# A change to a kernel

A Trainium2 kernel in raw Bass. Each change is traced through the code before it is run; then its result is given, and at the end why.

## The inputs

The reference program's inputs, by name, type and shape:

~~~text
L0_attn_x: float32 [4, 1024, 256]
L0_attn_W_in: float32 [1024, 256]
L0_attn_conv_w: float32 [512, 1, 3]
L0_attn_conv_b: float32 [512]
L0_attn_W_xproj: float32 [96, 512]
L0_attn_W_dt: float32 [512, 64]
L0_attn_b_dt: float32 [512]
L0_attn_A_log: float32 [16]
L0_attn_D: float32 [512]
L0_attn_W_out: float32 [256, 512]
L0_ffn_router_w: float32 [8, 256]
L0_ffn_router_b: float32 [8]
L0_ffn_expert_w: float32 [8, 256, 256]
L0_ffn_expert_b: float32 [8, 256]
L1_attn_wq: float32 [256, 1024]
L1_attn_wk: float32 [256, 1024]
L1_attn_wv: float32 [256, 1024]
L1_attn_wo: float32 [1024, 256]
L1_attn_proj: float32 [64, 64]
L1_attn_w1: float32 [256, 1024]
L1_attn_b1: float32 [1024]
L1_attn_w2: float32 [1024, 256]
L1_attn_b2: float32 [256]
L1_attn_g1: float32 [256]
L1_attn_beta1: float32 [256]
L1_attn_g2: float32 [256]
L1_attn_beta2: float32 [256]
L1_ffn_wqkv: float32 [2, 256, 1536]
L1_ffn_q_scale: float32 [2, 64]
L1_ffn_k_scale: float32 [2, 64]
L1_ffn_wo: float32 [2, 512, 256]
L1_ffn_ln_g: float32 [2, 256]
L1_ffn_ln_b: float32 [2, 256]
L1_ffn_w1: float32 [2, 256, 1364]
L1_ffn_b1: float32 [2, 1364]
L1_ffn_w2: float32 [2, 682, 256]
L1_ffn_b2: float32 [2, 256]
~~~

## The kernel

This version passes the check below. Parts that the changes do not touch are left out, as marked.

~~~python
import concourse.bass as bass
from concourse import mybir
from contextlib import ExitStack
import numpy as np
FP32 = mybir.dt.float32
BF16 = mybir.dt.bfloat16
ALU = mybir.AluOpType
ACT = mybir.ActivationFunctionType
AX = mybir.AxisListType
P = 128
B, L, D = 4, 1024, 256
T = B * L
KD = D // P
BLK = 512
TB = BLK // P
# ... lines 16 to 21 left out
E = 8
# ... lines 23 to 34 left out
class Turn:
    def __init__(self, pair, side):
        self.pair, self.side = pair, side
        self.i = pair * 2 + side
    def next(self):
        return Turn(self.pair, 1) if self.side == 0 else Turn(self.pair + 1, 0)
    def before(self):
        return Turn(self.pair, 0) if self.side else Turn(self.pair - 1, 1)
# ... lines 43 to 46 left out
    def __init__(self, sem, per=1, credit=0):
        self.sem, self.per, self.credit = sem, per, credit * per
    def at(self, i, k=None):
        return i * self.per + (self.credit + (self.per if k is None else k))
class Transfers:
    def __init__(self, sems, per=1, credit=0):
        self.sems, self.per, self.credit = sems, 16 * per, 16 * per * credit
    def at(self, turn, back=0):
        return turn.pair * self.per + (self.credit + self.per * (1 - back))
# ... lines 56 to 59 left out
        for sem in (c.sems if isinstance(c, Transfers) else [c.sem]):
# ... lines 61 to 66 left out
        self.nc, self.ctx, self.tag, self.sems, self.earlier = nc, ctx, tag, [], earlier
# ... lines 68 to 73 left out
        self.sems.extend(sem for sem, total in pending)
# ... lines 75 to 81 left out
    def counter(self, name, per=1, credit=0):
        return Counter(self.sem(name), per, credit)
    def transfer(self, name, per=1, credit=0):
        return Transfers([self.sem(f"{name}{s}") for s in range(2)], per, credit)
    def lasting_transfer(self, name, per=1, credit=0):
# ... lines 87 to 89 left out
        self.nc, self.tag, self.sems = nc, tag, []
# ... lines 91 to 93 left out
    def transfer(self, name, per=1):
        return Transfers([self.sem(f"{name}{s}") for s in range(2)], per)
    def counter(self, name, per=1):
        return Counter(self.sem(name), per)
class Weights:
# ... lines 99 to 101 left out
    def sb(self, name, shape, dt=FP32):
        return self.memory.enter_context(self.nc.sbuf_tensor(f"{self.tag}_{name}", shape, dt))
def tiles_of(rows):
    return rows.rearrange("(t p) d -> p t d", p=P)
def block_rows(stream, turn, shift=0):
# ... lines 107 to 111 left out
        last = nc.vector.bn_stats(sums[:, t, :], x[:, t, :])
# ... lines 113 to 116 left out
        last = nc.vector.bn_aggr(mv[:, t, :], sums[:, t, :])
    last.then_inc(mv_ready.sem, 1)
def rstd_of(nc, pool, mv, rstd, eps, minus_half, n, mv_ready, eps_added, rstd_ready, i):
    pool.wait_ge(mv_ready.sem, mv_ready.at(i))
    nc.gpsimd.tensor_tensor(rstd[:, 0:n], mv[:, 0:n, 1], eps[:, 0:n], ALU.add).then_inc(eps_added.sem, 1)
    pool.wait_ge(eps_added.sem, eps_added.at(i))
    nc.gpsimd.tensor_tensor(rstd[:, 0:n], rstd[:, 0:n], minus_half[:, 0:n], ALU.pow).then_inc(rstd_ready.sem, 1)
def normalise(nc, out, x, mv, rstd, n):
    for t in range(n):
        last = nc.vector.tensor_scalar(out[:, t, :], x[:, t, :], mv[:, t, 0:1], rstd[:, t:t + 1],
                                       ALU.subtract, ALU.mult)
# ... lines 128 to 131 left out
def state_space_stage(nc, tag, w, src, dst, ident, ident_src, padded, sorted_rows, memory, following):
# ... lines 133 to 135 left out
    TX = TB + 1
    SLOTS = 3
    with ExitStack() as ctx:
# ... lines 139 to 148 left out
        minus_half, minus_one, eps = s.sb("minus_half", [P, TX]), s.sb("minus_one", [P, TX]), s.sb("eps", [P, TX])
# ... lines 150 to 384 left out
        def _(act):
# ... lines 386 to 404 left out
            def hidden(k, d):
                act.wait_ge(tp_ready.sem, tp_ready.at(k, d + 1))
                nc.scalar.activation(hT[:, k % 2, d, 0:BLK], pf[d][:, :], ACT.Copy).then_inc(hT_ready.sem, 1)
# ... lines 408 to 616 left out
        def _(dve):
# ... lines 618 to 724 left out
            def after_normal():
                dve.wait_ge(half_rstd.sem, half_rstd.at(2))
                nc.vector.tensor_scalar(h_after[:, :], x_after[:, :], mv[0:1, TB, 0:1], rstd[0:1, TB:TB + 1],
                                        ALU.subtract, ALU.mult).then_inc(h0_ready.sem, 1)
# ... lines 729 to 1089 left out
class MoeStart(Start):
    def __init__(self, nc, memory, tag, w, src, sorted_rows, blocks, ident):
# ... lines 1092 to 1094 left out
        cut = [0]
        def sb(name, shape, dt=FP32):
            return memory.enter_context(nc.sbuf_tensor(f"{tag}_{name}", shape, dt))
# ... lines 1098 to 1109 left out
        self.eps = sb("eps", [P, 1])
# ... lines 1111 to 1150 left out
    def constants(self, pool):
        self.nc.gpsimd.memset(self.zeros[:, :], 0.0).then_inc(self.zeros_made.sem, 1)
        self.nc.gpsimd.memset(self.eps[:, :], EPS).then_inc(self.consts.sem, 1)
# ... lines 1154 to 1184 left out
    def deviations(self, act, k):
# ... lines 1186 to 1190 left out
        self.nc.scalar.activation(self.log_var[:, :], self.mv[:, :, 1], ACT.Ln, bias=self.eps[:, 0:1]).then_inc(self.log_ready.sem, 1)
# ... lines 1192 to 1201 left out
    def hidden(self, act, k, banks):
        act.wait_ge(self.tp_ready.sem, self.tp_ready.at(k))
        if k >= 2:
            act.wait_ge(self.routed.sem, self.routed.at(k - 2))
        for d in range(KD):
            last = self.nc.scalar.activation(self.m.hT_all[:, k % 2, d, 0:BLK], banks[d][:, :], ACT.Copy)
        last.then_inc(self.hT_ready.sem, 1)
# ... lines 1209 to 1295 left out
def moe_stage(nc, tag, dst, sorted_rows, ident, upcoming, memory, started, following, pending):
    SLOTS, AHEAD, BANKS = 12, 4, 4
    with ExitStack() as ctx:
# ... lines 1299 to 1308 left out
        tp = [s.ps(f"tp{k}", [P, BLK]) for k in range(KD)]
# ... lines 1310 to 1359 left out
        def _(act):
# ... lines 1361 to 1367 left out
            def hidden(j):
                act.wait_ge(tile_tp.sem, tile_tp.at(j))
                if j >= AHEAD:
                    act.wait_ge(tile_made.sem, tile_made.at(j - AHEAD))
                nc.scalar.activation(tile_hidden(j), tp[j % 2][:, 0:D].rearrange("p (k t) -> p k t", t=P), ACT.Copy)\
                  .then_inc(tile_hT.sem, 1)
# ... lines 1374 to 1452 left out
        def _(pe):
# ... lines 1454 to 1460 left out
            def product(j):
                at, hidden = pe.value_load(columns[0:1, j:j + 1], min_val=0, max_val=(E - 1) * D), tile_hidden(j)
# ... lines 1463 to 1495 left out
class LinMemory:
    def __init__(self, nc, memory):
        def sb(name, shape):
            return memory.enter_context(nc.sbuf_tensor(f"lin_{name}", shape, FP32))
# ... lines 1500 to 1502 left out
        self.minus_half, self.eps = sb("minus_half", [P, 1]), sb("eps", [P, 1])
# ... lines 1504 to 1510 left out
class LinStart(Start):
# ... lines 1512 to 1524 left out
        for side in range(2):
            at = side * P
            sp.dma_start(self.m.x[:, side, 0, :], self.src[at:at + P, :]).then_inc(self.x_in.sems[side], 16)
    def constants(self, pool):
# ... lines 1529 to 1533 left out
        self.nc.gpsimd.memset(m.eps[:, :], EPS).then_inc(self.consts.sem, 1)
# ... lines 1535 to 1562 left out
    def factors(self, pool, i):
# ... lines 1564 to 1567 left out
        self.nc.gpsimd.tensor_tensor(m.rstd[:, :], m.mv[:, :, 1], m.eps[:, :], ALU.add).then_inc(steps.sem, 1)
        pool.wait_ge(steps.sem, steps.at(i, 1))
        self.nc.gpsimd.tensor_tensor(m.rstd[:, :], m.rstd[:, :], m.minus_half[:, :], ALU.pow).then_inc(self.rstd_ready.sem, 1)
# ... lines 1571 to 1575 left out
        self.nc.gpsimd.tensor_tensor(m.rstd2[:, :], m.rstd2[:, :], m.eps[:, :], ALU.add).then_inc(steps.sem, 1)
        pool.wait_ge(steps.sem, steps.at(i, 4))
        self.nc.gpsimd.tensor_tensor(m.rstd2[:, :], m.rstd2[:, :], m.minus_half[:, :], ALU.pow).then_inc(self.rstd2_ready.sem, 1)
    def normal(self, dve, i):
        m = self.m
        dve.wait_ge(self.rstd_ready.sem, self.rstd_ready.at(i))
        self.nc.vector.tensor_scalar(m.h[:, i, :], m.x[:, i, 0, :], m.mv[:, 0, 0:1], m.rstd[:, 0:1],
                                     ALU.subtract, ALU.mult).then_inc(self.h_ready.sem, 1)
# ... lines 1584 to 1591 left out
    def hidden(self, dve, bank):
        dve.wait_ge(self.tp_ready.sem, self.tp_ready.at(0))
        for k in range(KD):
            last = self.nc.vector.tensor_scalar(self.m.hT[:, k, :], bank[:, k * P:(k + 1) * P], self.own.gain[:, k:k + 1],
                                                self.own.offset[:, k:k + 1], ALU.mult, ALU.add)
        last.then_inc(self.hT_ready.sem, 1)
# ... lines 1598 to 1632 left out
    def values(self, act, banks):
        for g in range(2):
            act.wait_ge(self.proj_ready.sem, self.proj_ready.at(0, 5 + g))
            self.nc.scalar.activation(self.m.v[:, 0, g * (H1 // 2):(g + 1) * (H1 // 2), 0:DH],
                                      banks[g][:, :].rearrange("p (h d) -> p h d", d=DH), ACT.Copy)
# ... lines 1638 to 1661 left out
def linear_attention_stage(nc, tag, own, src, dst, ident, upcoming, memory, scores, attnT, y, started, following, pending, earlier):
# ... lines 1663 to 1668 left out
    with ExitStack() as ctx:
# ... lines 1670 to 1675 left out
        wqk, minus_half, eps, x, sums, mv, rstd, rstd2 = m.wqk, m.minus_half, m.eps, m.x, m.sums, m.mv, m.rstd, m.rstd2
# ... lines 1677 to 1694 left out
        v_ready = s.counter("v_ready", per=2, credit=1)
# ... lines 1696 to 1701 left out
        out_ready, y_ready = s.counter("out_ready"), s.counter("y_ready", credit=2)
# ... lines 1703 to 1711 left out
        def _(sp):
# ... lines 1713 to 1722 left out
            def body(turn, before, more, more2):
# ... lines 1724 to 1731 left out
                if before:
                    sp.wait_ge(y_ready.sem, y_ready.at(turn.i - 1))
# ... lines 1734 to 1739 left out
            sp.wait_ge(y_ready.sem, y_ready.at(NT - 1))
            sp.dma_start(rows(dst, Turn(NT // 2 - 1, 1)), y[:, 1, :]).then_inc(y_out.sems[1], 16)
        @block.gpsimd
        def _(pool):
# ... lines 1744 to 1748 left out
            def front(turn):
                i = turn.i
                pool.wait_ge(mv_ready.sem, mv_ready.at(i))
                nc.gpsimd.tensor_tensor(rstd[:, :], mv[:, :, 1], eps[:, :], ALU.add).then_inc(eps_added.sem, 1)
                pool.wait_ge(eps_added.sem, eps_added.at(i, 1))
                nc.gpsimd.tensor_tensor(rstd[:, :], rstd[:, :], minus_half[:, :], ALU.pow).then_inc(rstd_ready.sem, 1)
# ... lines 1755 to 1759 left out
                nc.gpsimd.tensor_tensor(rstd2[:, :], rstd2[:, :], eps[:, :], ALU.add).then_inc(eps_added.sem, 1)
                pool.wait_ge(eps_added.sem, eps_added.at(i, 4))
                nc.gpsimd.tensor_tensor(rstd2[:, :], rstd2[:, :], minus_half[:, :], ALU.pow).then_inc(rstd2_ready.sem, 1)
# ... lines 1763 to 1769 left out
        def _(act):
# ... lines 1771 to 1778 left out
            def values(turn, g):
                act.wait_ge(proj_ready.sem, proj_ready.at(turn.i, 5 + g))
                heads = H1 // 2
                nc.scalar.activation(v[:, turn.side, g * heads:(g + 1) * heads, 0:DH],
                                                value_banks[g][:, :].rearrange("p (h d) -> p h d", d=DH), ACT.Copy).then_inc(v_ready.sem, 1)
            def body(turn, before, more, more2):
# ... lines 1785 to 1790 left out
                act.wait_ge(y_ready.sem, y_ready.at(turn.i - 1))
# ... lines 1792 to 1803 left out
        def _(dve):
# ... lines 1805 to 1809 left out
            def front(turn):
                dve.wait_ge(rstd_ready.sem, rstd_ready.at(turn.i))
                nc.vector.tensor_scalar(h[:, turn.side, :], x[:, turn.side, 0, :], mv[:, 0, 0:1],
                                                   rstd[:, 0:1], ALU.subtract, ALU.mult).then_inc(h_ready.sem, 1)
# ... lines 1814 to 1816 left out
            def hidden(turn):
                dve.wait_ge(tp_ready.sem, tp_ready.at(turn.i))
                for k in range(KD):
                    last = nc.vector.tensor_scalar(hT[:, k, :], pt[:, k * P:(k + 1) * P], gain[:, k:k + 1],
                                                   offset[:, k:k + 1], ALU.mult, ALU.add)
                last.then_inc(hT_ready.sem, 1)
# ... lines 1823 to 1835 left out
            def residual(turn):
                dve.wait_ge(kept.sem, kept.at(turn.i))
                dve.wait_ge(out_ready.sem, out_ready.at(turn.i))
                dve.wait_ge(y_out.sems[turn.side], y_out.at(turn, back=1))
                nc.vector.tensor_tensor(y[:, turn.side, :], h_keep[:, :], pt[:, 0:D], ALU.add).then_inc(y_ready.sem, 1)
# ... lines 1841 to 1890 left out
        def _(pe):
            give_turn(pe, tp_ready, proj_ready)
            def transposes(turn):
                pe.wait_ge(n_ready.sem, n_ready.at(turn.i))
                pe.wait_ge(hT_ready.sem, hT_ready.at(turn.i - 1))
                pe.wait_ge(y_ready.sem, y_ready.at(turn.i - 2))
# ... lines 1897 to 1899 left out
            def queries_keys(turn):
                pe.wait_ge(hT_ready.sem, hT_ready.at(turn.i))
                for g in range(4):
                    if g < 2:
                        pe.wait_ge(v_ready.sem, v_ready.at(turn.i - 1, 2 - g))
# ... lines 1905 to 1916 left out
            def values(turn, g):
                pe.wait_ge(phi_ready.sem, phi_ready.at(turn.i, 2 + 2 * g))
                for k in range(KD):
                    last = nc.tensor.matmul(value_banks[g][:, :], hT[:, k, :], wv[:, k, g * 512:(g + 1) * 512],
                                            start=(k == 0), stop=(k == KD - 1))
                last.then_inc(proj_ready.sem, 1)
# ... lines 1923 to 1937 left out
            def body(turn, before, more, more2):
# ... lines 1939 to 1952 left out
                else:
                    pe.wait_ge(v_ready.sem, v_ready.at(i))
                    following.transposes(pe, pa)
                pe.wait_ge(v_ready.sem, v_ready.at(i))
# ... lines 1957 to 2019 left out
        self.w, self.glu, self.ff = w, glu, HID2 if glu else FF1
# ... lines 2021 to 2036 left out
class BlockMemory:
    def __init__(self, nc, memory):
        def sb(name, shape):
            return memory.enter_context(nc.sbuf_tensor(f"block_{name}", shape, FP32))
        self.minus_half, self.eps = sb("minus_half", [P, TB]), sb("eps", [P, TB])
# ... lines 2042 to 2047 left out
        wide, yn = sb("wide", [P, 4 * TB * D]), sb("yn", [P, 2 * TB * D])
        xs, add = wide[:, 0:2 * TB * D], wide[:, 2 * TB * D:4 * TB * D]
        self.xs, self.add, self.yn = rows(xs), rows(add), rows(yn)
# ... lines 2051 to 2058 left out
        more = sb("more", [P, 3 * TB * ROW])
# ... lines 2060 to 2070 left out
class BlockStart(Start):
# ... lines 2072 to 2080 left out
        for side in range(2):
# ... lines 2082 to 2090 left out
    def constants(self, pool):
        self.nc.gpsimd.memset(self.m.minus_half[:, :], -0.5)
        self.nc.gpsimd.memset(self.m.eps[:, :], EPS).then_inc(self.consts.sem, 1)
# ... lines 2094 to 2111 left out
    def hidden(self, dve, banks):
        dve.wait_ge(self.own.loaded, self.own.total)
        dve.wait_ge(self.tp_ready.sem, self.tp_ready.at(0))
        for k in range(KD):
            self.nc.vector.tensor_scalar(self.m.hT[:, k, :], banks[k][:, :], self.own.gain[:, k:k + 1],
                                         self.own.offset[:, k:k + 1], ALU.mult, ALU.add)
def ffn_stage(nc, tag, glu, own, src, shift_src, add_src, out_flat, out_padded, norm_out, ident, upcoming,
              memory, started, following, pending, earlier):
    ff = HID2 if glu else FF1
# ... lines 2121 to 2123 left out
    with ExitStack() as ctx:
# ... lines 2125 to 2130 left out
        minus_half, eps, x = memory.minus_half, memory.eps, memory.x
# ... lines 2132 to 2136 left out
        gel = s.sb("gel", [P, 2, BLK]) if glu else None
        y, yn = memory.y, memory.yn
        tp = [s.ps(f"tp{k}", [P, BLK]) for k in range(KD)]
        up = [s.ps(f"up{k}", [P, BLK]) for k in range(4)]
# ... lines 2141 to 2150 left out
        gel_ready = s.counter("gel_ready", per=MT) if glu else None
        act_ready, act_cleared = s.counter("act_ready", per=MT, credit=1), s.counter("act_cleared")
        dn_ready = s.counter("dn_ready", per=TB, credit=1)
        res_part, res_ready = s.counter("res_part"), s.counter("res_ready")
        y_ready = s.counter("y_ready", per=TB, credit=2)
        y_out = s.lasting_transfer("y_out", per=(out_flat is not None) + (out_padded is not None and not norm_out), credit=1)
        if norm_out:
# ... lines 2158 to 2163 stand in the diff
        block = ctx.enter_context(nc.Block())
        def arrived(eng, turn):
            if started and turn.pair == 0:
                eng.wait_ge(first_in.sems[turn.side], first_in.at(turn))
            elif started:
                eng.wait_ge(x_in.sems[turn.side], x_in.at(turn, back=1))
# ... lines 2170 to 2172 left out
        def _(sp):
# ... lines 2174 to 2190 left out
            def store(turn):
                sp.wait_ge(y_ready.sem, y_ready.at(turn.i))
                if out_flat is not None:
                    sp.dma_start(flat_rows(out_flat, turn), y[:, turn.side, :, :]).then_inc(y_out.sems[turn.side], 16)
                if out_padded is not None and not norm_out:
                    sp.dma_start(block_rows(out_padded, turn), y[:, turn.side, :, :]).then_inc(y_out.sems[turn.side], 16)
                if norm_out:
                    sp.wait_ge(yn_ready.sem, yn_ready.at(turn.i))
                    sp.dma_start(block_rows(out_padded, turn), yn[:, turn.side, :, :]).then_inc(yn_out.sems[turn.side], 16)
            for pair in range(NBLK // 2 - 1):
                for side in range(2):
                    sp.wait_ge(res_ready.sem, res_ready.at(Turn(pair, side).i))
                    sp.wait_ge(n_ready.sem, n_ready.at(Turn(pair, side).i))
                    load(Turn(pair + 1, side))
                    store(Turn(pair, side))
# ... lines 2206 to 2214 left out
        def _(pool):
            give_credit(pool, y_ready, y_out)
            if norm_out:
                give_credit(pool, yn_out)
            if started:
                give_turn(pool, eps_added, rstd_ready)
            else:
                nc.gpsimd.memset(minus_half[:, :], -0.5)
                nc.gpsimd.memset(eps[:, :], EPS).then_inc(consts.sem, 1)
# ... lines 2224 to 2229 left out
            def front(turn):
                rstd_of(nc, pool, mv, rstd, eps, minus_half, TB, mv_ready, eps_added, rstd_ready, turn.i)
            def body(turn, more):
                if more and not glu:
                    front(turn.next())
                arrived(pool, turn)
                pool.wait_ge(y_ready.sem, y_ready.at(turn.i - 1))
# ... lines 2237 to 2242 left out
                    pool.wait_ge(res_part.sem, res_part.at(turn.i))
                    nc.gpsimd.tensor_tensor(res[:, :, :], res[:, :, :], add[:, turn.side, :, :], ALU.add).then_inc(res_ready.sem, 1)
                if more and glu:
                    front(turn.next())
# ... lines 2247 to 2254 stand in the diff
            turns(pool, NBLK, body)
        @block.scalar
        def _(act_eng):
            give_credit(act_eng, act_ready)
            act_eng.wait_ge(own.loaded, own.total)
            def body(turn, more):
                for m, width in enumerate(widths):
                    if glu:
                        act_eng.wait_ge(up_ready.sem, up_ready.at(turn.i, m + 1))
                        if m >= 2:
                            act_eng.wait_ge(act_ready.sem, act_ready.at(turn.i, m - 1))
                        else:
                            act_eng.wait_ge(act_ready.sem, act_ready.at(turn.i - 1, MT - 1 + m))
                        low = P // 2 if width < P else 0
                        bank = up[2 * (m % 2) + (width == P)]
                        nc.scalar.activation(gel[0:width, m % 2, :], bank[low:low + width, :],
                                             ACT.Gelu, bias=b1[low:low + width, 1, m:m + 1]).then_inc(gel_ready.sem, 1)
                    else:
                        act_eng.wait_ge(up_ready.sem, up_ready.at(turn.i, m + 1))
                        if m == 0:
                            act_eng.wait_ge(dn_ready.sem, dn_ready.at(turn.i - 1))
                        nc.scalar.activation(act[0:width, m, :], up[m % 4][0:width, :],
                                                          ACT.Gelu, bias=b1[0:width, 0, m:m + 1]).then_inc(act_ready.sem, 1)
                    if not more and following:
                        if m == 0:
                            following.hidden(act_eng, tp)
# ... lines 2281 to 2290 stand in the diff
            give_credit(dve, hT_ready)
            if started:
                give_turn(dve, hT_ready, sums_ready, mv_ready, n_ready)
# ... lines 2294 to 2299 left out
            def hidden(turn):
                dve.wait_ge(tp_ready.sem, tp_ready.at(turn.i))
                for k in range(KD):
                    last = nc.vector.tensor_scalar(hT[:, k, :], tp[k][:, :], gain[:, k:k + 1], offset[:, k:k + 1],
                                                   ALU.mult, ALU.add)
                last.then_inc(hT_ready.sem, 1)
            def residual(turn, t):
                dve.wait_ge(dn_ready.sem, dn_ready.at(turn.i, t + 1))
                nc.vector.tensor_tensor(y[:, turn.side, t, :], res[:, t, :], dn[t % 2][:, 0:D], ALU.add).then_inc(y_ready.sem, 1)
            def gated_body(turn, more):
                for m, width in enumerate(widths):
# ... lines 2311 to 2313 left out
                    nc.vector.scalar_tensor_tensor(
                        act[0:width, m, :], up[2 * (m % 2)][0:width, :], b1[0:width, 0, m:m + 1],
                        gel[0:width, m % 2, :], ALU.add, ALU.mult).then_inc(act_ready.sem, 1)
                    if not more and following:
                        if m == 1:
                            following.rotate(dve, tp, 0)
                            following.rotate(dve, tp, 1)
# ... lines 2321 to 2324 left out
                        elif m == 4:
                            following.keys(dve, tp)
# ... lines 2327 to 2329 left out
                dve.wait_ge(y_out.sems[turn.side], y_out.at(turn, back=1))
                residual(turn, 0)
                if more:
                    normal(turn.next())
                residual(turn, 1)
                residual(turn, 2)
# ... lines 2336 to 2341 stand in the diff
                    normal(turn.next())
                    hidden(turn.next())
                elif following:
                    following.rotate(dve, tp, 0)
                    following.rotate(dve, tp, 1)
                    following.square_sums(dve)
                    following.unit_keys(dve)
                    following.keys(dve, tp)
                dve.wait_ge(res_ready.sem, res_ready.at(turn.i))
# ... lines 2351 to 2357 stand in the diff
                    dve.wait_ge(yn_out.sems[turn.side], yn_out.at(turn, back=1))
                    normalise(nc, yn[:, turn.side, :, :], y[:, turn.side, :, :], ymv, yrstd, TB).then_inc(yn_ready.sem, 1)
            dve.wait_ge(own.loaded, own.total)
            if not started:
                statistics(Turn(0, 0))
                normal(Turn(0, 0))
                hidden(Turn(0, 0))
            if widths[-1] < P:
                dve.wait_ge(act_cleared.sem, act_cleared.at(0))
            turns(dve, NBLK, gated_body if glu else plain_body)
        @block.tensor
        def _(pe):
# ... lines 2370 to 2372 left out
            def transposes(turn):
                pe.wait_ge(n_ready.sem, n_ready.at(turn.i))
                pe.wait_ge(hT_ready.sem, hT_ready.at(turn.i - 1))
                for k in range(KD):
                    for t in range(TB):
                        last = nc.tensor.transpose(tp[k][:, t * P:(t + 1) * P], n[:, t, k * P:(k + 1) * P], ident)
                last.then_inc(tp_ready.sem, 1)
            def body(turn, more):
                pe.wait_ge(hT_ready.sem, hT_ready.at(turn.i))
                for m, width in enumerate(widths):
                    depth = 2 if glu else 4
# ... lines 2384 to 2387 left out
                    for g in range(1 + (glu and width == P)):
                        bank = up[2 * (m % 2) + g] if glu else up[m % 4]
                        at = g * full + m * P if width == P else (1 + glu) * full
# ... lines 2391 to 2393 left out
                    last.then_inc(up_ready.sem, 1)
                    if not more and following:
                        if m == 0:
                            following.transposes(pe, tp)
# ... lines 2398 to 2409 stand in the diff
                for t in range(TB):
                    if more and glu and t == TB - 1:
                        transposes(turn.next())
                    if t >= 2:
                        pe.wait_ge(y_ready.sem, y_ready.at(turn.i, t - 1))
                    else:
                        pe.wait_ge(y_ready.sem, y_ready.at(turn.i - 1, TB - 1 + t))
                    for m in range(MT):
                        if t == 0 and m == MT - 1:
                            pe.wait_ge(act_ready.sem, act_ready.at(turn.i))
# ... lines 2420 to 2425 stand in the diff
            turns(pe, NBLK, body)
    return [(t.sems[side], t.total(NBLK // 2)) for t in ([y_out, yn_out] if norm_out else [y_out]) for side in range(2)], s.sems
class WindowConstants(Weights):
    def __init__(self, nc, memory, tag, w):
# ... lines 2430 to 2448 left out
        for at, vec in ((0, "q_scale"), (1, "k_scale")):
# ... lines 2450 to 2455 left out
class WindowMemory:
    def __init__(self, nc, memory, blocks):
        def sb(name, shape):
            return memory.enter_context(nc.sbuf_tensor(f"tile_{name}", shape, FP32))
        self.minus_half, self.ss_kept = sb("minus_half", [P, 2, H2]), sb("ss_kept", [P, 2, H2])
# ... lines 2461 to 2470 left out
class WindowStart(Start):
    def __init__(self, nc, tag, own, src, memory, ident):
        super().__init__(nc, tag)
        self.own, self.src, self.m, self.ident = own, src, memory, ident
        self.x_in, self.res_in = self.transfer("x_in", per=3), self.transfer("res_in")
        self.zeroed, self.table_ready = self.counter("zeroed"), self.counter("table_ready")
        self.tp_ready, self.hT_ready = self.counter("tp_ready"), self.counter("hT_ready")
        self.proj_ready, self.sq_ready = self.counter("proj_ready", per=3), self.counter("sq_ready", per=2)
# ... lines 2479 to 2485 stand in the diff
            sp.dma_start(self.m.xs[:, side, 0:D // 2], self.src[at + 1:at + 1 + P, 0:D // 2]).then_inc(arrived, 16)
            sp.dma_start(self.m.xs[:, side, D // 2:D], self.src[at:at + P, D // 2:D]).then_inc(arrived, 16)
            sp.dma_start(self.m.raw[:, side, :], self.own.w["tables"][at:at + P, :]).then_inc(arrived, 16)
            sp.dma_start(self.m.x[:, side, :], self.src[at + 1:at + 1 + P, :]).then_inc(self.res_in.sems[side], 16)
    def constants(self, pool):
        self.nc.gpsimd.memset(self.m.kT[:, :, :, :], 0.0)
        self.nc.gpsimd.memset(self.m.v[:, :, :, :], 0.0)
        self.nc.gpsimd.memset(self.m.minus_half[:, :, :], -0.5).then_inc(self.zeroed.sem, 1)
# ... lines 2494 to 2496 left out
        for side in range(2):
# ... lines 2498 to 2506 left out
    def hidden(self, act, banks):
        act.wait_ge(self.tp_ready.sem, self.tp_ready.at(0))
        self.nc.scalar.activation(self.m.hT[:, :, :], banks[0][:, 0:KD * P].rearrange("p (k t) -> p k t", t=P),
                                  ACT.Copy).then_inc(self.hT_ready.sem, 1)
    def project(self, pe, banks, g):
        if g == 0:
            pe.wait_ge(self.hT_ready.sem, self.hT_ready.at(0))
        elif g == 2:
            pe.wait_ge(self.rot_ready.sem, self.rot_ready.at(0, 1))
            pe.wait_ge(self.sq_ready.sem, self.sq_ready.at(0, 1))
        for k in range(KD):
            last = self.nc.tensor.matmul(banks[1 if g != 1 else 0][:, :], self.m.hT[:, k, :],
                                         self.own.wqkv[:, k, g * INNER:(g + 1) * INNER], start=(k == 0), stop=(k == KD - 1))
        last.then_inc(self.proj_ready.sem, 1)
    def rotate(self, dve, banks, j):
# ... lines 2522 to 2533 left out
        last.then_inc(self.rot_ready.sem, 1)
    def square(self, act, banks, j):
        act.wait_ge(self.rot_ready.sem, self.rot_ready.at(0, j + 1))
        self.nc.scalar.activation(self.m.squares[:, j, :], banks[1 - j][:, :], ACT.Square).then_inc(self.sq_ready.sem, 1)
    def square_sums(self, dve):
        dve.wait_ge(self.sq_ready.sem, self.sq_ready.at(0))
        self.nc.vector.tensor_reduce(self.m.ss[:, :, :], self.m.squares[:, :, :].rearrange("p j (h d) -> p j h d", d=DH),
                                     AX.X, ALU.add).then_inc(self.ss_ready.sem, 1)
    def rotation(self, pool):
        m = self.m
        for j in range(2):
            pool.wait_ge(self.rot_ready.sem, self.rot_ready.at(0, j + 1))
# ... lines 2546 to 2550 left out
        for j in (1, 0):
            last = self.nc.gpsimd.tensor_tensor(m.rn[:, 0, j, :], m.ss_kept[:, j, :], m.minus_half[:, j, :], ALU.pow)
            if j:
                last.then_inc(self.rn_ready.sem, 1)
    def values(self, act, banks):
        act.wait_ge(self.zeroed.sem, self.zeroed.at(0))
        act.wait_ge(self.proj_ready.sem, self.proj_ready.at(0))
        self.nc.scalar.activation(self.m.v[:, 0, :, :], banks[1][:, :].rearrange("p (h d) -> p h d", d=DH),
                                  ACT.Copy).then_inc(self.v_ready.sem, 1)
    def query_rows(self, pe, banks):
        pe.wait_ge(self.sum_ready.sem, self.sum_ready.at(0, 1))
        pe.wait_ge(self.rot_ready.sem, self.rot_ready.at(0))
# ... lines 2563 to 2571 stand in the diff
        dve.wait_ge(self.rn_ready.sem, self.rn_ready.at(0))
        dve.wait_ge(self.sum_ready.sem, self.sum_ready.at(0))
# ... lines 2574 to 2588 stand in the diff
    with ExitStack() as ctx:
        s = Scope(nc, ctx, tag, earlier)
        s.adopt(own)
        s.adopt_stores(pending)
# ... lines 2593 to 2595 left out
        minus_half, ss_kept, x, xs, raw, table = memory.minus_half, memory.ss_kept, memory.x, memory.xs, memory.raw, memory.table
# ... lines 2597 to 2613 left out
        proj_ready, sq_ready = s.counter("proj_ready", per=3), s.counter("sq_ready", per=2, credit=1)
        ss_steps, rn_ready = s.counter("ss_steps", per=2, credit=1), s.counter("rn_ready", per=2, credit=1)
        kept_ready = s.counter("kept_ready", per=2)
        rot_ready, sum_ready = s.counter("rot_ready", per=2, credit=1), s.counter("sum_ready", per=2, credit=1)
        k_unit_ready = s.counter("k_unit_ready")
        v_ready = s.counter("v_ready", credit=1)
# ... lines 2620 to 2627 left out
        out_ready, y_ready = s.counter("out_ready"), s.counter("y_ready", credit=3)
# ... lines 2629 to 2643 left out
        def _(sp):
# ... lines 2645 to 2666 left out
            def body(turn, before, more, more2):
# ... lines 2668 to 2671 left out
                if turn.i >= 2:
                    sp.wait_ge(y_ready.sem, y_ready.at(turn.i - 2))
# ... lines 2674 to 2680 left out
            for side in range(2):
                sp.wait_ge(y_ready.sem, y_ready.at(NT - 2 + side))
                store(Turn(NT // 2 - 1, side))
        @block.gpsimd
        def _(pool):
# ... lines 2686 to 2693 left out
            def rotation(turn):
                for j in range(2):
                    pool.wait_ge(rot_ready.sem, rot_ready.at(turn.i, j + 1))
                    pool.wait_ge(qkt_ready.sem, qkt_ready.at(turn.i - 1, j + 1))
                    nc.gpsimd.tensor_tensor(rotated[:, j, :], straight[:, j, :], turned[:, j, :], ALU.add).then_inc(sum_ready.sem, 1)
            def norms(turn, j):
# ... lines 2700 to 2702 left out
                nc.gpsimd.tensor_tensor(rn[:, turn.side, j, :], ss_kept[:, j, :], minus_half[:, j, :], ALU.pow).then_inc(rn_ready.sem, 1)
# ... lines 2704 to 2710 left out
            def body(turn, before, more, more2):
# ... lines 2712 to 2718 left out
                if more2:
                    front(Turn(turn.pair + 1, turn.side))
# ... lines 2721 to 2724 left out
        def _(act):
            give_credit(act, hT_ready, sq_ready, v_ready, exp_ready)
            give_turn(act, hT_ready, sq_ready, v_ready, qT_ready)
            def hidden(turn):
                act.wait_ge(tp_ready.sem, tp_ready.at(turn.i))
                nc.scalar.activation(hT[:, :, :], pt[:, 0:KD * P].rearrange("p (k t) -> p k t", t=P), ACT.Copy).then_inc(hT_ready.sem, 1)
            def square(turn, j):
                act.wait_ge(rot_ready.sem, rot_ready.at(turn.i, j + 1))
                act.wait_ge(ss_steps.sem, ss_steps.at(turn.i - 1, 2 - j))
                nc.scalar.activation(squares[:, j, :], pa[j][:, :], ACT.Square).then_inc(sq_ready.sem, 1)
            def queries(turn):
                act.wait_ge(qkt_ready.sem, qkt_ready.at(turn.i, 1))
                nc.scalar.activation(qT[:, :, :], pp[0][:, :].rearrange("p (r t) -> p r t", t=P), ACT.Copy).then_inc(qT_ready.sem, 1)
            def values(turn):
                act.wait_ge(proj_ready.sem, proj_ready.at(turn.i, 3))
                nc.scalar.activation(v_of[turn.i % 3], pa[0][:, :].rearrange("p (h d) -> p h d", d=DH),
                                                ACT.Copy).then_inc(v_ready.sem, 1)
# ... lines 2742 to 2760 left out
            def body(turn, before, more, more2):
                if before:
                    if turn.i >= 2:
                        act.wait_ge(ot_made.sem, ot_made.at(turn.i - 2))
                    values(turn)
                exps(turn, 0, 0)
                exps(turn, 0, 1)
                if more:
                    square(turn.next(), 0)
                if before:
# ... lines 2771 to 2780 stand in the diff
            hidden(Turn(0, 1))
            trailing(act, body)
            columns(Turn(NT // 2 - 1, 1), 1)
        @block.vector
        def _(dve):
            give_credit(dve, ss_steps, rot_ready, oT_ready, y_ready, y_out)
            give_turn(dve, ss_steps, rot_ready, k_unit_ready, kT_ready)
            def rotate(turn, j):
# ... lines 2789 to 2801 left out
                last.then_inc(rot_ready.sem, 1)
            def square_sums(turn, j):
                dve.wait_ge(sq_ready.sem, sq_ready.at(turn.i, j + 1))
# ... lines 2805 to 2853 left out
            def residual(turn):
                dve.wait_ge(out_ready.sem, out_ready.at(turn.i))
                dve.wait_ge(res_in.sems[turn.side], res_in.at(turn))
                dve.wait_ge(y_out.sems[turn.side], y_out.at(turn, back=1))
                nc.vector.tensor_tensor(y[:, turn.side, :], x[:, turn.side, :], pt[:, 0:D], ALU.add).then_inc(y_ready.sem, 1)
# ... lines 2859 to 2893 left out
        def _(pe):
# ... lines 2895 to 2897 left out
            def transposes(turn):
                pe.wait_ge(x_in.sems[turn.side], x_in.at(turn))
                pe.wait_ge(hT_ready.sem, hT_ready.at(turn.i - 1))
                pe.wait_ge(y_ready.sem, y_ready.at(turn.i - 4))
# ... lines 2902 to 2904 left out
            def project(turn, g):
                bank = pa[g % 2]
                pe.wait_ge(hT_ready.sem, hT_ready.at(turn.i))
                if g == 0:
                    pe.wait_ge(v_ready.sem, v_ready.at(turn.i - 1))
                elif g == 1:
                    pe.wait_ge(rot_ready.sem, rot_ready.at(turn.i - 1, 2))
                    pe.wait_ge(sq_ready.sem, sq_ready.at(turn.i - 1, 2))
                else:
                    pe.wait_ge(rot_ready.sem, rot_ready.at(turn.i, 1))
                    pe.wait_ge(sq_ready.sem, sq_ready.at(turn.i, 1))
                for k in range(KD):
                    last = nc.tensor.matmul(bank[:, :], hT[:, k, :], wqkv[:, k, g * INNER:(g + 1) * INNER],
                                            start=(k == 0), stop=(k == KD - 1))
                last.then_inc(proj_ready.sem, 1)
            def scores(turn, g):
# ... lines 2921 to 2929 left out
                for r in range(2):
                    for a in range(2):
                        for at, width in key_runs(turn, a):
                            for j in range(2):
                                rows, queries = slice(j * DH, (j + 1) * DH), slice(a * DH, (a + 1) * DH)
# ... lines 2935 to 2969 left out
            def weighted(turn):
# ... lines 2971 to 2973 left out
                pe.wait_ge(v_ready.sem, v_ready.at(i))
# ... lines 2975 to 2989 left out
            def begin_output(turn, hidden):
                pe.wait_ge(oT_ready.sem, oT_ready.at(turn.i))
                pe.wait_ge(y_ready.sem, y_ready.at(turn.i - 1))
                if hidden is not None:
                    pe.wait_ge(hT_ready.sem, hT_ready.at(hidden.i))
                output(turn, 0)
            def body(turn, before, more, more2):
# ... lines 2997 to 3000 left out
                else:
                    pe.wait_ge(v_ready.sem, v_ready.at(turn.i))
                    pe.wait_ge(rot_ready.sem, rot_ready.at(turn.i))
                    pe.wait_ge(sq_ready.sem, sq_ready.at(turn.i))
# ... lines 3005 to 3043 left out
    own, before = np.where(j <= t, 0.0, MASKED), np.where(j >= t, 0.0, MASKED)
    return np.concatenate([own, before, before, own], axis=1).astype(np.float32)
def program(nc, a, out):
# ... lines 3047 to 3053 left out
    with nc.sbuf_tensor("ident", [P, P], FP32) as ident_sb, ExitStack() as memory:
# ... lines 3055 to 3073 left out
        win, glu = [window_weights(0)], [gated_weights(0)]
# ... lines 3075 to 3147 left out
~~~

## The check

Each version is built for the chip and then run in the instruction-level simulator with its race detector on. The run must end, and the outputs must be finite and agree with the reference within bounds. A version can fail by a data race, a semaphore race, a deadlock, NaN or inf, wrong values, a read of memory that it has not written, or a refusal by the build. The simulator fills memory that was never written with NaN and refuses most reads of bytes that still belong to an earlier tile. The race detector takes semaphore waits and drains, with what follows from them, as order. Queue order serves between TensorE's matmuls and transposes, except in the row-tile case below; on another engine it does not order a compute instruction's write after an earlier compute instruction's read, whatever the distance. It also counts as data races, when nothing orders them, two engines on one PSUM bank and 32-partition quadrant, reads included; two matmuls from different row tiles of one tiling mode into one bank and quadrant; and two Pool instructions in which different Q7 cores both read or both write the same 16 partitions, the cores being counted from each operand's start partition. A wait on an engine's compute instruction covers its earlier compute instructions. Most reads of SBUF or PSUM bytes last written under another tensor's name are refused, padding included.

## Change 1, to the kernel above

~~~diff
--- before.py
+++ after.py
@@ -2158,6 +2158,8 @@
             ysums_ready, ymv_ready = s.counter("ysums_ready", per=2), s.counter("ymv_ready")
             yeps_added, yrstd_ready = s.counter("yeps_added"), s.counter("yrstd_ready")
             yn_ready = s.counter("yn_ready")
+            tail_sums, tail_mv = s.counter("tail_sums"), s.counter("tail_mv")
+            tail_eps, tail_rstd = s.counter("tail_eps"), s.counter("tail_rstd")
             yn_out = s.lasting_transfer("yn_out", credit=1)
             ysums, ymv, yrstd = s.sb("ysums", [P, TB, 6]), s.sb("ymv", [P, TB, 2]), s.sb("yrstd", [P, TB])
         sent = yn_out if norm_out else y_out
@@ -2247,8 +2249,11 @@
                 if not more and following:
                     following.tables(pool)
                     following.rotation(pool)
-                if norm_out:
+                if norm_out and more:
                     rstd_of(nc, pool, ymv, yrstd, eps, minus_half, TB, ymv_ready, yeps_added, yrstd_ready, turn.i)
+                elif norm_out:
+                    for t in range(TB):
+                        rstd_of(nc, pool, ymv[:, t:t + 1, :], yrstd[:, t:t + 1], eps, minus_half, 1, tail_mv, tail_eps, tail_rstd, t)
             if not started:
                 front(Turn(0, 0))
             pool.wait_ge(own.loaded, own.total)
@@ -2281,10 +2286,13 @@
                         elif m == (1 if glu else 2):
                             following.square(act_eng, tp, 0)
                             following.square(act_eng, tp, 1)
-                        elif m == (2 if glu else 4):
+                        elif glu and m == 2:
                             following.values(act_eng, tp)
-                        elif m == (3 if glu else 5):
+                        elif glu and m == 3:
                             following.queries(act_eng, tp)
+                if not more and following and not glu:
+                    following.queries(act_eng, tp)
+                    following.values(act_eng, up)
             turns(act_eng, NBLK, body)
         @block.vector
         def _(dve):
@@ -2336,6 +2344,17 @@
                 if more:
                     hidden(turn.next())
                 residual(turn, 3)
+            def tile_statistics(turn, t):
+                dve.wait_ge(y_ready.sem, y_ready.at(turn.i, t + 1))
+                nc.vector.bn_stats(ysums[:, t, :], y[:, turn.side, t, :]).then_inc(tail_sums.sem, 1)
+                dve.wait_ge(tail_sums.sem, tail_sums.at(t))
+                nc.vector.bn_aggr(ymv[:, t, :], ysums[:, t, :]).then_inc(tail_mv.sem, 1)
+            def tile_normal(turn, t):
+                dve.wait_ge(tail_rstd.sem, tail_rstd.at(t))
+                if t == 0:
+                    dve.wait_ge(yn_out.sems[turn.side], yn_out.at(turn, back=1))
+                return nc.vector.tensor_scalar(yn[:, turn.side, t, :], y[:, turn.side, t, :], ymv[:, t, 0:1],
+                                               yrstd[:, t:t + 1], ALU.subtract, ALU.mult)
             def plain_body(turn, more):
                 if more:
                     statistics(turn.next())
@@ -2351,7 +2370,13 @@
                 dve.wait_ge(y_out.sems[turn.side], y_out.at(turn, back=1))
                 for t in range(TB):
                     residual(turn, t)
-                if norm_out:
+                    if norm_out and not more:
+                        tile_statistics(turn, t)
+                        if t:
+                            tile_normal(turn, t - 1)
+                if norm_out and not more:
+                    tile_normal(turn, TB - 1).then_inc(yn_ready.sem, 1)
+                elif norm_out:
                     dve.wait_ge(y_ready.sem, y_ready.at(turn.i))
                     stats_of(nc, dve, y[:, turn.side, :, :], TB, ysums, ymv, ysums_ready, ymv_ready, turn.i)
                     dve.wait_ge(yrstd_ready.sem, yrstd_ready.at(turn.i))
@@ -2398,12 +2423,12 @@
                         elif m == (1 if glu else 2):
                             following.project(pe, tp, 0)
                             following.project(pe, tp, 1)
-                        elif m == (2 if glu else 4):
+                        elif glu and m == 2:
                             following.project(pe, tp, 2)
-                        elif m == (3 if glu else 5):
+                        elif glu and m == 3:
                             following.query_rows(pe, tp)
                         elif m == (4 if glu else 7):
-                            following.key_rows(pe, tp)
+                            following.key_rows(pe, tp, ahead_of_values=not glu)
                 if more and not glu:
                     transposes(turn.next())
                 pe.wait_ge(act_ready.sem, act_ready.at(turn.i, MT - 1))
@@ -2420,6 +2445,9 @@
                         last = nc.tensor.matmul(dn[t % 2][:, 0:D], act[:, m, t * P:(t + 1) * P],
                                                 w2[:, m, :], start=(m == 0), stop=(m == MT - 1))
                     last.then_inc(dn_ready.sem, 1)
+                if not more and following and not glu:
+                    following.query_rows(pe, tp)
+                    following.project(pe, up, 2)
             pe.wait_ge(own.loaded, own.total)
             if not started:
                 transposes(Turn(0, 0))
@@ -2479,7 +2507,7 @@
         self.rot_ready, self.sum_ready = self.counter("rot_ready", per=2), self.counter("sum_ready", per=2)
         self.ss_ready, self.kept_ready, self.rn_ready = self.counter("ss_ready"), self.counter("kept_ready"), self.counter("rn_ready")
         self.unit_ready, self.v_ready = self.counter("unit_ready"), self.counter("v_ready")
-        self.rows_ready = self.counter("rows_ready", per=2)
+        self.queries_turned, self.keys_turned = self.counter("queries_turned"), self.counter("keys_turned")
     def load(self, sp):
         for side in range(2):
             at, arrived = side * P, self.x_in.sems[side]
@@ -2563,9 +2591,9 @@
         pe.wait_ge(self.sq_ready.sem, self.sq_ready.at(0))
         for r in range(H2 // 2):
             last = self.nc.tensor.transpose(banks[0][:, r * P:(r + 1) * P], self.m.rotated[:, 0, r * P:(r + 1) * P], self.ident)
-        last.then_inc(self.rows_ready.sem, 1)
+        last.then_inc(self.queries_turned.sem, 1)
     def queries(self, act, banks):
-        act.wait_ge(self.rows_ready.sem, self.rows_ready.at(0, 1))
+        act.wait_ge(self.queries_turned.sem, self.queries_turned.at(0))
         self.nc.scalar.activation(self.m.qT[:, :, :], banks[0][:, :].rearrange("p (r t) -> p r t", t=P), ACT.Copy)
     def unit_keys(self, dve):
         m = self.m
@@ -2574,15 +2602,19 @@
         self.nc.vector.tensor_tensor(
             m.k_unit[:, :].rearrange("p (h d) -> p h d", d=DH), m.rotated[:, 1, :].rearrange("p (h d) -> p h d", d=DH),
             m.rn[:, 0, 1, :].unsqueeze(2).to_broadcast([P, H2, DH]), ALU.mult).then_inc(self.unit_ready.sem, 1)
-    def key_rows(self, pe, banks):
+    def key_rows(self, pe, banks, ahead_of_values=False):
         pe.wait_ge(self.unit_ready.sem, self.unit_ready.at(0))
-        pe.wait_ge(self.v_ready.sem, self.v_ready.at(0))
+        if ahead_of_values:
+            pe.wait_ge(self.rot_ready.sem, self.rot_ready.at(0, 1))
+            pe.wait_ge(self.sq_ready.sem, self.sq_ready.at(0, 1))
+        else:
+            pe.wait_ge(self.v_ready.sem, self.v_ready.at(0))
         for r in range(H2 // 2):
             last = self.nc.tensor.transpose(banks[1][:, r * P:(r + 1) * P], self.m.k_unit[:, r * P:(r + 1) * P], self.ident)
-        last.then_inc(self.rows_ready.sem, 1)
+        last.then_inc(self.keys_turned.sem, 1)
     def keys(self, dve, banks):
         dve.wait_ge(self.zeroed.sem, self.zeroed.at(0))
-        dve.wait_ge(self.rows_ready.sem, self.rows_ready.at(0))
+        dve.wait_ge(self.keys_turned.sem, self.keys_turned.at(0))
         self.nc.vector.tensor_copy(self.m.kT[:, :, 0, :], banks[1][:, :].rearrange("p (r t) -> p r t", t=P))
 def window_attention_stage(nc, tag, own, src, dst, ident, upcoming, memory, started, following, pending, earlier):
     PR = H2 // 2
@@ -2771,10 +2803,10 @@
                     columns(turn.before(), 1)
                 if more:
                     square(turn.next(), 1)
+                if more2:
+                    hidden(Turn(turn.pair + 1, turn.side))
                 exps(turn, 1, 0)
                 exps(turn, 1, 1)
-                if more2:
-                    hidden(Turn(turn.pair + 1, turn.side))
                 columns(turn, 0)
                 if more:
                     queries(turn.next())
~~~

### Trace

1. Hunks in order.
 - Counters `tail_sums`, `tail_mv`, `tail_eps`, `tail_rstd` are added under `norm_out`.
 - Pool: the last turn calls `rstd_of` once per tile, on one-column slices of `ymv` and `yrstd`.
 - ACT: in the plain stage, `queries` (tp[0]) and `values` (now `up`) move behind the m loop.
 - DVE: `tile_statistics` and `tile_normal` are added and interleaved with the last turn's residuals.
 - PE: in the plain stage, `key_rows` stays at m == 7 with a flag, while `query_rows` and `project(…, up, 2)` move behind the down products.
 - `WindowStart`: `rows_ready` is split into `queries_turned` and `keys_turned`, and `key_rows` gets other waits when flagged.
 - Window ACT body: `hidden(Turn(turn.pair + 1, turn.side))` moves ahead of `exps(turn, 1, 0)`.

2. Counter values in the tail. The new counters have per=1 and no credit, so `at(t)` is t+1.
 - At t=0, DVE waits `y_ready.at(turn.i, 1)`, its own residual, then `bn_stats` raises `tail_sums` to 1. DVE waits for 1, and `bn_aggr` raises `tail_mv` to 1.
 - Pool waits `tail_mv` ≥ 1, adds eps, waits `tail_eps` ≥ 1, and `pow` raises `tail_rstd` to 1.
 - At t=1 the same counters reach 2, then `tile_normal(turn, 0)` waits `tail_rstd` ≥ 1. At t=3 they reach 4, and `tile_normal(turn, 3)` follows the loop.
 - Each counter has one incrementing engine, and the totals match.

3. Does the last turn overwrite statistics still being read? The previous turn's `normalise` reads `ymv` and `yrstd`. DVE's wait on `y_ready.at(turn.i, t + 1)` names a later DVE residual, so it covers that normalise before `bn_aggr` writes. Pool writes `yrstd` only after `tail_mv`, which comes after it on DVE. The earlier `bn_aggr` reads of `ysums` are covered by the same wait. Tiles use disjoint columns, so Pool's tile t does not touch what `tile_normal(t - 1)` reads.

4. Is `yn` overwritten before its store? `tile_normal` with t == 0 is the first write and waits `yn_out.at(turn, back=1)`, as the replaced line did. Only tile 3's write raises `yn_ready`, by 1, and a wait on it covers the three earlier tiles. SP's `yn_ready.at(turn.i)` still sees one increment per turn.

5. Operand shapes: `ymv[:, t:t + 1, :]` indexed `[:, 0:1, 1]` gives [P, 1], matching `yrstd[:, t:t+1][:, 0:1]` and `eps[:, 0:1]`. All are SBUF, so Pool may use them; the Trainium skill's PSUM page bars it only from PSUM.

6. PSUM for the moved projection. `project` with g=2 picks `banks[1]`, now `up[1]`; its waits on `rot_ready` and `sq_ready` guard tp[1], not up[1]. Who last read up[1]? ACT's Gelu with m % 4 == 1. PE waits `act_ready.at(turn.i)`, all MT of the last turn, before the down product at t == 0, m == MT − 1, so those reads are over. `values` reads `banks[1]` of `up`, the same bank, after `proj_ready.at(0)` = 3. The matmul passes start at k == 0, so old sums do not remain.

7. tp[1]. Project 0 writes it; `rotate` 0 and `square` 0 read it. Flagged `key_rows` waits `rot_ready.at(0, 1)` and `sq_ready.at(0, 1)`, the two readers, then transposes `k_unit` after `unit_ready`. V no longer passes through this bank, so the removed `v_ready` wait guarded nothing here. `keys` waits `keys_turned` = 1 and reads it.

8. tp[0]. Project 1 writes it, and `query_rows` waits both `rot_ready` and both `sq_ready`, plus `sum_ready.at(0, 1)`. `queries` waits `queries_turned` ≥ 1. During the tail DVE reads `dn`, while ACT reads tp[0] and up[1], all separate tensors.

9. In the gated stage the order is project 2, query rows, key rows. `keys` formerly waited for two row counts and now for its own one; it reads only tp[1]. The unflagged `key_rows` keeps `v_ready`, which frees that bank from `values`.

10. Can the plain tail deadlock? PE project 0 and 1 at m == 2 need `hidden`, after ACT's m == 0. ACT's squares need the DVE rotations; DVE needs squares, then Pool's `rotation`, then `unit_keys`. PE at m == 7 waits `unit_ready`, which needs nothing later of PE or ACT. DVE `keys` follows, then the residuals. Pool has passed `rotation` before its tail loop, since `rn_ready` let `unit_keys` go. PE's t ≥ 2 wait on `y_ready.at(turn.i, t - 1)` needs residual t − 2; of the new tail waits, DVE meets before that residual at most those of older tiles' statistics. ACT's `queries` and `values` follow all Gelus, and PE's down products need only those. No cycle appears.

11. Who orders `qT` and `v` before the next stage? `queries` has no increment, and in the plain stage no printed wait takes `v_ready` now. What stands between stages is the end of the block, whose code is not shown. `rotation` already leaves its j = 0 `pow` without an increment, so carried results without a named wait exist. Nothing printed shows a reader racing these writes.

12. The moved `hidden` in the window stage. For middle turn i it waits `tp_ready.at(i + 2)`; that wait also covers PE's earlier reads of `hT`, so the write hazard is the same wherever ACT issues it. Could PE's transposes of i+2 need `exps(turn, 1, ·)`? Their printed waits are `hT_ready` of i+1, `y_ready` of i−2 and `x_in`. The projections of turn i+1 need `v_ready` of i (values, issued earlier) and squares of i+1, both of which precede the moved line. On those waits nothing depends on the later exps. The place of these transposes in PE's body, against `weighted`, is among lines left out.

13. The riskiest new access is `project(pe, up, 2)` writing up[1], closed by `pe.wait_ge(act_ready.sem, act_ready.at(turn.i))`. What remains open is a queue cycle through the moved `hidden` and the order at block end; neither has a printed line against it. The semaphore total cannot be formed. The forecast is a pass, with deadlock the main residual risk.

Verdict before the run: it passes the check (chance of passing: 77 in 100).

### Result

The version passed the check. It also gave the right result on a Trainium2 chip.

## Why change 1 passed

A near version deadlocked:

~~~text
DeadlockException: Deadlock detected!
simulate(): machine quiescent with 50 timeline(s) still parked — deadlock:
  core 0 I-26942: parked on SemWait { wait: SyncWait { sync_type: semaphore, id: 179, ant_name: Some("mlp_y_ready"), wait_mode: sem_ge_imm, wait_value: Some(40), wait_reg: None }, receive_overhead_ns: 0 }
  core 0 I-27078: parked on SemWait { wait: SyncWait { sync_type: semaphore, id: 230, ant_name: Some("mlp_tail_mv"), wait_mode: sem_ge_imm, wait_value: Some(1), wait_reg: None }, receive_overhead_ns: 35 }
[cut]
~~~

From that version to this one:

~~~diff
--- before.py
+++ after.py
@@ -2508,5 +2508,5 @@
         self.ss_ready, self.kept_ready, self.rn_ready = self.counter("ss_ready"), self.counter("kept_ready"), self.counter("rn_ready")
         self.unit_ready, self.v_ready = self.counter("unit_ready"), self.counter("v_ready")
-        self.rows_ready = self.counter("rows_ready", per=2)
+        self.queries_turned, self.keys_turned = self.counter("queries_turned"), self.counter("keys_turned")
     def load(self, sp):
         for side in range(2):
@@ -2592,7 +2592,7 @@
         for r in range(H2 // 2):
             last = self.nc.tensor.transpose(banks[0][:, r * P:(r + 1) * P], self.m.rotated[:, 0, r * P:(r + 1) * P], self.ident)
-        last.then_inc(self.rows_ready.sem, 1)
+        last.then_inc(self.queries_turned.sem, 1)
     def queries(self, act, banks):
-        act.wait_ge(self.rows_ready.sem, self.rows_ready.at(0, 1))
+        act.wait_ge(self.queries_turned.sem, self.queries_turned.at(0))
         self.nc.scalar.activation(self.m.qT[:, :, :], banks[0][:, :].rearrange("p (r t) -> p r t", t=P), ACT.Copy)
     def unit_keys(self, dve):
@@ -2612,8 +2612,8 @@
         for r in range(H2 // 2):
             last = self.nc.tensor.transpose(banks[1][:, r * P:(r + 1) * P], self.m.k_unit[:, r * P:(r + 1) * P], self.ident)
-        last.then_inc(self.rows_ready.sem, 1)
+        last.then_inc(self.keys_turned.sem, 1)
     def keys(self, dve, banks):
         dve.wait_ge(self.zeroed.sem, self.zeroed.at(0))
-        dve.wait_ge(self.rows_ready.sem, self.rows_ready.at(0))
+        dve.wait_ge(self.keys_turned.sem, self.keys_turned.at(0))
         self.nc.vector.tensor_copy(self.m.kT[:, :, 0, :], banks[1][:, :].rearrange("p (r t) -> p r t", t=P))
 def window_attention_stage(nc, tag, own, src, dst, ident, upcoming, memory, started, following, pending, earlier):
~~~

The easiest place to break is the order on PE and DVE in the plain stage's last turn. PE runs `following.key_rows` at m == 7, but `following.query_rows` only after the down products. DVE runs `following.keys` before its residuals. From t = 2 the down products wait `y_ready.at(turn.i, t - 1)`, which those residuals raise.

The near version used one `rows_ready` with per=2. `keys` waited for `rows_ready.at(0)` = 2, and the second increment came from `query_rows`. So DVE needed `query_rows`, PE needed residual 0 to reach it, and residual 0 stood behind `keys`. The rule comes from the code: a shared total also waits for the later producer.

The message fits. y_ready 40 is 7·4 + 8 + 4, the value that SP's last `store` waits for, so that is likely the first parked instruction. `mlp_tail_mv` 1 is Pool's first tail `rstd_of`, starved because no residual ran. The cut list does not show the DVE and PE pair, so that pair is likely, read from the code.

Now `keys` waits `keys_turned.at(0)` = 1, raised at m == 7. `queries_turned` also matters: with the shared count, `rows_ready.at(0, 1)` = 1 would have been met by `key_rows`, before the query transposes.

The trace in hindsight. Step 10 decided it, with step 7's "`keys` waits `keys_turned` = 1". Together they give the right order, although no step says that `keys` must not count `query_rows`; step 9 treats the split only for the gated stage.

Step 10 is false in "PE's down products need only those" (the Gelus): they also wait `y_ready`, 37 at t = 2 and 38 at t = 3 in the last turn, as the same step's earlier sentence implies.

Step 8 takes `dn` as separate from `tp` and `up`, though its allocation is left out. Steps 11 and 12 rest on left-out lines for the block's end and PE's body. The result settles the doubts in step 13: no queue cycle, no race at the block's end, and enough semaphores for this build.

To carry over. When one of two producers that share a counter is moved behind work that depends on a consumer of the other, check whether that consumer waits for the shared total, and whether the lower count can now be met by the wrong producer.
